# A change to a kernel

A Trainium2 kernel in raw Bass. Each change is traced through the code before it is run; then its result is given, and at the end why.

## The inputs

From the reference program:

~~~python
kernel_name = 'mk_conv_attn_hybrid_d2_conv_nchw128_r2_78ef41'
_drawn_inputs = setup_inputs
def setup_inputs(seed: int=0):
    np.random.seed(seed)
    _w = jnp.asarray
    def _rec_inputs():
        import jax
        import jax.numpy as jnp
        _gk = jax.random.key(seed)
        x = -0.0005207 + 1.001 * jax.random.normal(jax.random.fold_in(_gk, 1), (4, 64, 32, 32), jnp.float32)
        return x
    x = _rec_inputs()
    def _L0_conv_setup():
        import jax, jax.numpy as jnp
        import numpy as np
        B, C, H, W = (4, 64, 32, 32)
        MEDIA_C = 32
        key = jax.random.key(seed)
        ks = jax.random.split(key, 5)
        return {'x': jax.random.normal(ks[0], (B, C, H, W), dtype=jnp.float32), 'wq': jax.random.normal(ks[1], (MEDIA_C, C), dtype=jnp.float32) * (1.0 / np.sqrt(C)), 'wk': jax.random.normal(ks[2], (MEDIA_C, C), dtype=jnp.float32) * (1.0 / np.sqrt(C)), 'wv': jax.random.normal(ks[3], (MEDIA_C, C), dtype=jnp.float32) * (1.0 / np.sqrt(C)), 'wo': jax.random.normal(ks[4], (C, MEDIA_C), dtype=jnp.float32) * (1.0 / np.sqrt(MEDIA_C))}
    _L0_conv_all = _L0_conv_setup()
    _L0_conv_in = {k: v for k, v in _L0_conv_all.items() if k in ('wq', 'wk', 'wv', 'wo')}
    del _L0_conv_all
    def _L1_attn_setup():
        import jax, jax.numpy as jnp
        import numpy as np
        key = jax.random.key(seed)
        inputs = jax.random.normal(key, (4, 2048, 64), dtype=jnp.float32)
        return {'inputs': inputs}
    _L1_attn_all = _L1_attn_setup()
    _L1_attn_in = {k: v for k, v in _L1_attn_all.items() if k in ()}
    del _L1_attn_all
    def _L1_ffn_setup():
        import jax, jax.numpy as jnp
        import numpy as np
        B, N, D, C, E, K = (8, 4096, 64, 64, 8, 2)
        key = jax.random.key(seed)
        k0, k1, k2 = jax.random.split(key, 3)
        x = jax.random.normal(k0, (B, N, D), dtype=jnp.float32)
        router_w = jax.random.normal(k1, (D, E), dtype=jnp.float32) * 0.05
        router_b = jnp.zeros((E,), dtype=jnp.float32)
        expert_w = jax.random.normal(k2, (E, D, C), dtype=jnp.float32) * (1.0 / np.sqrt(D))
        expert_b = jnp.zeros((E, C), dtype=jnp.float32)
        return {'x': x, 'router_w': router_w, 'router_b': router_b, 'expert_w': expert_w, 'expert_b': expert_b}
    _L1_ffn_all = _L1_ffn_setup()
    _L1_ffn_in = {k: v for k, v in _L1_ffn_all.items() if k in ('router_w', 'router_b', 'expert_w', 'expert_b')}
    del _L1_ffn_all
    return {'x': x, 'L0_conv_wq': _L0_conv_in['wq'], 'L0_conv_wk': _L0_conv_in['wk'], 'L0_conv_wv': _L0_conv_in['wv'], 'L0_conv_wo': _L0_conv_in['wo'], 'L1_ffn_router_w': _L1_ffn_in['router_w'], 'L1_ffn_router_b': _L1_ffn_in['router_b'], 'L1_ffn_expert_w': _L1_ffn_in['expert_w'], 'L1_ffn_expert_b': _L1_ffn_in['expert_b']}
def setup_inputs(seed=0):
    import zlib
    import numpy as np
    out = dict(_drawn_inputs(seed))
    spreads = {'L1_ffn_router_b': (0.0, 0.1), 'L1_ffn_expert_b': (0.0, 0.274)}
    factors = {}
    for name, (base, spread) in spreads.items():
        noise = np.random.default_rng([zlib.crc32(name.encode()), seed]).standard_normal(out[name].shape)
        drawn = base * np.exp(spread * noise) if base else spread * noise
        out[name] = jnp.asarray(drawn.astype(out[name].dtype))
    for name, factor in factors.items():
        out[name] = (out[name] * factor).astype(out[name].dtype)
    return out
~~~

## The kernel

This version passes the check below. Parts that the changes do not touch are left out, as marked.

~~~python
from contextlib import ExitStack
import concourse.bass as bass
from concourse import mybir
ALU = mybir.AluOpType
ACT = mybir.ActivationFunctionType
AX = mybir.AxisListType
F32 = mybir.dt.float32
F32R = mybir.dt.float32r
F16 = mybir.dt.float16
P = 128
B, C, N, M, E = 4, 64, 1024, 32, 8
CHUNK = 512
T = N // P
EPS = 1e-5
ONE = M
ROW = 3 * M
ROOT_C = float(C) ** 0.5
SHIFT = float(C) / 2
RING = 3
DEEP = 4
# ... lines 21 to 25 left out
HEAD = [("w3", 0), ("q", 0), ("k", 0), ("vx", 0)] + per_tile("mx", 0) + [("q", 1), ("k", 1), ("mr", 0)]
FIRST = [("st0", 0), ("st1", 0), ("mx0", 1), ("st2", 0), ("mx1", 1), ("st3", 0), ("mx2", 1), ("mx3", 1), ("st4", 0),
         ("mx4", 1), ("st5", 0), ("mx5", 1), ("st6", 0), ("mx6", 1), ("st7", 0), ("mx7", 1), ("vx", 1), ("mr", 1),
         ("po", 0)]
SECOND = [("st0", 1), ("st1", 1), ("st2", 1), ("q", 2), ("st3", 1), ("k", 2), ("st4", 1), ("vx", 2), ("st5", 1),
          ("uT", 0), ("st6", 1), ("st7", 1)]
THIRD = [("s0", 0), ("s1", 0), ("po", 1), ("mx0", 2), ("s2", 0), ("mx1", 2), ("s3", 0), ("mx2", 2), ("s4", 0),
         ("mx3", 2), ("s5", 0), ("q", 3), ("uT", 1), ("mx4", 2), ("s6", 0), ("k", 3), ("mx5", 2), ("s7", 0),
         ("mx6", 2), ("mx7", 2), ("vx", 3), ("mr", 2)]
FOURTH = [(f"st{j}", 2) for j in range(6)] + [("wT", 0), ("st6", 2), ("st7", 2), ("rt", 0)]
FIFTH = [("s0", 1), ("s1", 1), ("po", 2), ("mx0", 3), ("s2", 1), ("mx1", 3), ("s3", 1), ("mx2", 3), ("e0", 0),
         ("s4", 1), ("mx3", 3), ("s5", 1), ("uT", 2), ("e1", 0), ("mx4", 3), ("s6", 1), ("mx5", 3), ("e2", 0),
         ("s7", 1), ("mx6", 3), ("mx7", 3), ("e3", 0), ("mr", 3)]
SIXTH = [("st0", 3), ("st1", 3), ("st2", 3), ("st3", 3), ("yT", 0), ("st4", 3), ("st5", 3), ("wT", 1), ("st6", 3),
         ("st7", 3), ("rt", 1)]
SEVENTH = [("s0", 2), ("s1", 2), ("po", 3), ("s2", 2), ("s3", 2), ("e0", 1), ("s4", 2), ("e1", 1), ("s5", 2),
           ("uT", 3), ("e2", 1), ("s6", 2), ("e3", 1), ("s7", 2)]
EIGHTH = [("s0", 3), ("s1", 3), ("s2", 3), ("s3", 3), ("yT", 1), ("s4", 3), ("s5", 3), ("wT", 2), ("s6", 3),
          ("rt", 2), ("s7", 3)]
TAIL = [("e0", 2), ("e1", 2), ("wT", 3), ("e2", 2), ("rt", 3), ("e3", 2), ("e0", 3), ("e1", 3), ("yT", 2),
        ("e2", 3), ("e3", 3)]
ORDER = HEAD + FIRST + SECOND + THIRD + FOURTH + FIFTH + SIXTH + SEVENTH + EIGHTH + TAIL
PLACE = {use: (n % RING, n) for n, use in enumerate(ORDER)}
def chunk(h):
    return slice(h * CHUNK, (h + 1) * CHUNK)
def col(tile):
    return (tile % 2) * CHUNK + (tile // 2) * P
def build(nc, x, wq, wk, wv, wo, rw, rb, ew, eb, out):
    ctx = ExitStack()
    with ctx:
        def sb(name, shape, dt=F32):
            return ctx.enter_context(nc.sbuf_tensor(name, shape, dt))
        def sem(name):
            return ctx.enter_context(nc.semaphore(name))
        def two(name, shape, dt=F32):
            return [sb(f"{name}_{n}", shape, dt) for n in range(2)]
        ident = sb("ident", [P, P])
        ident_h = sb("ident_h", [P, P], F16)
        ident_r = sb("ident_r", [P, P], F32R)
        filler = sb("filler", [P, CHUNK], F16)
        minus_half = sb("minus_half", [P, T])
        shift = sb("shift", [P, 1])
        ramp = sb("ramp", [P, T, E])
        w3 = sb("w3", [ROW, 2, C])
# ... lines 70 to 77 stand in the diff
        e2 = sb("e2", [P, E * C], F32R)
        r_in = sb("r_in", [P, E])
        r12 = sb("r12", [P, 2, E], F32R)
        rb_all = sb("rb_all", [P, E])
        eb_in = sb("eb_in", [T * E, C])
        eb_blk = sb("eb_blk", [T * E, T, C])
        tile_mask = sb("tile_mask", [T * E, T])
        xin = sb("xin", [P, B, N])
        xst = sb("xst", [P, N], F32R)
        qst = two("qst", [P, N], F32R)
        kst = two("kst", [P, N], F32R)
        val = two("val", [P, T, C])
        xt = two("xt", [P, T, C])
        tok1 = two("tok1", [P, T, C])
        u = two("u", [P, T, C])
        zst = two("zst", [P, N], F16)
        zsw = two("zsw", [P, N], F16)
        rsum2 = two("rsum2", [P, T])
        tok2 = two("tok2", [P, T, C])
        wst = two("wst", [P, N], F32R)
# ... lines 98 to 104 stand in the diff
        rinv1 = sb("rinv1", [P, T])
        tdiv = sb("tdiv", [P, T, C])
        stats1 = sb("stats1", [P, T, 6])
        sm1 = sb("sm1", [P, 7, T])
        cen1 = sb("cen1", [P, T, C])
        uhl = sb("uhl", [P, T, 3, C], F16)
        rinv2 = sb("rinv2", [P, T])
        att2 = sb("att2", [P, CHUNK])
# ... lines 113 to 134 left out
        ring = ctx.enter_context(nc.psum_tensor("ring", [P, RING, 2, CHUNK], F32))
        acc1 = ctx.enter_context(nc.psum_tensor("acc1", [P, CHUNK], F32))
        acc2 = ctx.enter_context(nc.psum_tensor("acc2", [P, CHUNK], F32))
        sum2 = [acc2, acc2, acc2, acc1]
        gates_at = [acc1, acc1, acc2, acc2]
        s_fill = sem("ring_filled")
        s_const = sem("const_ready")
        s_filler = sem("filler_ready")
        s_pool = sem("pool_step")
# ... lines 144 to 148 left out
        s_wr1 = sem("weights_rounded")
        s_wts = sem("weights_split")
        s_woT = sem("wo_turned")
        s_wblk = sem("wo_blk_ready")
        s_er = sem("experts_rounded")
        s_es = sem("experts_split")
        s_xr = sem("x_rounded")
        s_xs = sem("x_split")
        s_qr = sem("q_rounded")
        s_kr = sem("k_rounded")
# ... lines 159 to 165 stand in the diff
        s_p1 = sem("probs1_ready")
        s_av1 = sem("agg_summed")
        s_agg = sem("agg_ready")
        s_po = sem("projection_read")
        s_t1 = sem("tok1_step")
        s_tk1 = sem("tok1_ready")
        s_ln1 = sem("ln1_step")
# ... lines 173 to 180 left out
        s_z = sem("z_ready")
# ... lines 182 to 206 left out
        s_prod = sem("prods_ready")
        s_half = sem("prods_used")
        s_tree = sem("tree_step")
        s_tail = sem("last_experts_summed")
        s_tail_v = sem("last_experts_summed_v")
        s_yT = sem("last_y_turned")
        s_y = sem("y_ready")
# ... lines 214 to 221 stand in the diff
            family, at = {"mx": s_mx, "st": s_p1, "s": s_p2, "e": s_prod}[name[:-1]], int(name[-1])
            return family, (T // 2 if name[0] == "e" else T) * b + at + 1
        def filled(engine, name, b):
            buf, n = PLACE[(name, b)]
            engine.wait_ge(s_fill, n + 1)
            return ring[:, buf]
        def flat(buf):
            return buf.rearrange("p a n -> p (a n)")
# ... lines 230 to 240 left out
        def _(sp):
# ... lines 242 to 245 left out
            for n, w in enumerate((wq, wk, wv)):
                sp.dma_start(w3[n * M:(n + 1) * M, :, :], w.unsqueeze(1).to_broadcast([M, 2, C])).then_inc(s_w3, 16)
            sp.wait_ge(s_const, 1)
# ... lines 249 to 254 left out
            sp.dma_start(rb_all[:, :], rb.rearrange("(a e) -> a e", a=1).to_broadcast([P, E])).then_inc(s_ew, 16)
# ... lines 256 to 265 left out
            for half_sum in range(2):
                sp.wait_ge(s_ob, B + half_sum)
                lo, hi = half_sum * CHUNK // 2, (half_sum + 1) * CHUNK // 2
                for h in range(2):
                    sp.dma_start(flat_out[b * C:(b + 1) * C, h * CHUNK + lo:h * CHUNK + hi],
                                 ob[b % 2][h * C:(h + 1) * C, lo:hi]).then_inc(s_out[b % 2], 16)
            sp.wait_ge(s_out[0], 2 * 32)
            sp.wait_ge(s_out[1], 3 * 32)
        @block.gpsimd
        def _(pool):
            pool.memset(wo4[:, :, :], 0.0).then_inc(s_const, 1)
            pool.memset(ident[:, :], 0.0).then_inc(s_pool, 1)
# ... lines 278 to 291 stand in the diff
            for home in range(2):
                pool.memset(gate[home][:, T:2 * T, :], 0.0)
            for e in range(E):
                pool.memset(ramp[:, :, e:e + 1], float(E - e))
            pool.memset(tile_mask[:, :], 1.0).then_inc(s_pool, 1)
            pool.wait_ge(s_pool, 5)
            pool.affine_select(out=tile_mask[:, :], in_=tile_mask[:, :], compare_op=ALU.is_ge, fill=0.0, base=0,
                               pattern=[[-E, T]], channel_multiplier=1).then_inc(s_pool, 1)
            pool.wait_ge(s_pool, 6)
            pool.affine_select(out=tile_mask[:, :], in_=tile_mask[:, :], compare_op=ALU.is_ge, fill=0.0, base=E - 1,
                               pattern=[[E, T]], channel_multiplier=-1).then_inc(s_const, 1)
# ... lines 303 to 306 left out
            def split_x(b):
                pool.wait_ge(s_xr, b + 2)
                first = xst[C:P, :]
                pool.tensor_tensor(first, xin[C:P, b, :], first.bitcast(F32), ALU.subtract).then_inc(s_xs, 1)
                pool.wait_ge(s_xs, b + 2)
            def sum_pair(b, g):
                pool.wait_ge(s_prod, (T // 2) * b + g + 1)
                p = prod[:, g]
                pool.tensor_tensor(half[:, :, :, :], p[:, 0:E // 2], p[:, E // 2:E], ALU.add).then_inc(s_half, 1)
                pool.wait_ge(s_half, (T // 2) * b + g + 1)
                pool.tensor_tensor(quart[:, :, :, :], half[:, 0:E // 4], half[:, E // 4:E // 2], ALU.add).then_inc(s_tree, 1)
                pool.wait_ge(s_tree, ((T // 2) * b + g) * 2 + 1)
                pool.tensor_tensor(ysum[:, 2 * g:2 * g + 2, :], quart[:, 0], quart[:, 1], ALU.add).then_inc(s_tree, 1)
                pool.wait_ge(s_tree, ((T // 2) * b + g) * 2 + 2)
            def residual(b):
                pool.tensor_tensor(yres[:, :, :], ysum[:, :, :], tok2[b % 2][:, :, :], ALU.add).then_inc(s_pool, 1)
                pool.wait_ge(s_pool, 7 + b)
# ... lines 324 to 326 left out
                pool.tensor_tensor(y[:, :, :], yres[:, :, :], ybias[:, :, :], ALU.add).then_inc(s_y, 1)
# ... lines 328 to 331 left out
            pool.wait_ge(s_const, 5)
# ... lines 333 to 347 left out
            for n, g in enumerate(ON_POOL):
                pool.wait_ge(s_prod, (T // 2) * (B - 1) + g + 1)
                pool.tensor_tensor(half[:, :, :, :], prod[:, g, 0:E // 2], prod[:, g, E // 2:E], ALU.add).then_inc(s_half, 1)
                pool.wait_ge(s_half, before_half + n + 1)
                pool.tensor_tensor(quart[:, :, :, :], half[:, 0:E // 4], half[:, E // 4:E // 2], ALU.add).then_inc(s_tree, 1)
                pool.wait_ge(s_tree, before_tree + n + 1)
                pool.tensor_tensor(ysum[:, 2 * g:2 * g + 2, :], quart[:, 0], quart[:, 1], ALU.add).then_inc(s_tail, 1)
                pool.wait_ge(s_tail, n + 1)
        @block.tensor
        def _(pe):
            taken = iter(range(len(ORDER)))
            def take(name, b):
                buf, n = PLACE[(name, b)]
                assert n == next(taken), (name, b)
                if n >= RING:
                    pe.wait_ge(*release(*ORDER[n - RING]))
                return ring[:, buf]
            def project_qk(name, b):
                which = "qk".index(name)
                buf = take(name, b)
                if b:
                    pe.wait_ge(s_xs, b + 2)
                for h in range(2):
                    if b == 0 and which == 0:
                        pe.wait_ge(s_xs, h + 1)
                    rows = xst[:, h * CHUNK:(h + 1) * CHUNK]
                    pe.matmul(buf[0:ROW, h, :], w1[:, which].rearrange("p r m -> p (r m)"), rows, start=True, stop=False)
                    mm = pe.matmul(buf[0:ROW, h, :], w2[:, which].rearrange("p r m -> p (r m)"), rows, start=False, stop=True)
                    if b == 0 and h == 0:
                        mm.then_inc(s_qk0, 1)
                mm.then_inc(s_fill, 1)
            def project_v(b):
# ... lines 380 to 388 stand in the diff
                if tile == 0:
                    pe.wait_ge(s_qs, b + 2)
                    pe.wait_ge(s_ks, b + 2)
                home = b % 2
                for h in range(2):
                    mm = pe.matmul(buf[:, h, :], kst[home][0:ROW, col(tile):col(tile) + P],
                                   qst[home][0:ROW, h * CHUNK:(h + 1) * CHUNK], start=True, stop=True)
                mm.then_inc(s_fill, 1)
# ... lines 397 to 414 stand in the diff
                for h in range(2):
                    mm = pe.matmul(acc[h * C:(h + 1) * C, :], stationary[:, j, :], prob[:, j % DEEP, h * CHUNK:(h + 1) * CHUNK],
                                   start=(j == 0), stop=(j == T - 1))
# ... lines 418 to 423 stand in the diff
                    pe.wait_ge(s_gbs, 1)
                weigh(acc1, val[b % 2], prob1, j, s_p1, s_av1, b)
            def weigh2(b, j):
                if j == 0 and b == 0:
                    pe.wait_ge(s_wblk, 2)
                if j == 0 and b in (1, 2):
                    pe.wait_ge(s_oT, b)
# ... lines 431 to 439 left out
            def project_out(b):
                buf = take("po", b)
# ... lines 442 to 444 left out
                for t in range(4):
                    o = (t % 2) * 2 * (C + 1)
                    mm = pe.matmul(buf[:, t // 2, o:o + 2 * (C + 1)], agg[:, t * P:(t + 1) * P],
                                   wo_blk[:, :, :].rearrange("p h c -> p (h c)"), start=True, stop=True)
                mm.then_inc(s_fill, 1)
            def u_transposed(b):
                buf = take("uT", b)
                pe.wait_ge(s_uh, b + 1)
                pe.wait_ge(s_u, b + 1)
                for which in (1, 0):
                    for tile in range(T):
                        c = col(tile)
                        mm = pe.transpose(buf[:, which, :].bitcast(F16)[:, c:c + P],
                                          uhl[:, tile, which:which + 2, :].rearrange("p a c -> p (a c)"), ident_h[:, :])
                    if which:
                        mm.then_inc(s_uT, 1)
                mm.then_inc(s_fill, 1)
            def scores2(b, j):
                buf = take(f"s{j}", b)
                if j == 0:
                    pe.wait_ge(s_z, 2 * (b + 1))
                straight, swapped = zst[b % 2], zsw[b % 2]
                z = straight[:, col(j):col(j) + P]
                for h in range(2):
                    pe.matmul(buf[:, h, :], z, straight[:, h * CHUNK:(h + 1) * CHUNK], start=True, stop=False)
                    mm = pe.matmul(buf[:, h, :], z, swapped[:, h * CHUNK:(h + 1) * CHUNK], start=False, stop=True)
                mm.then_inc(s_fill, 1)
            def y_transposed(b):
# ... lines 473 to 475 left out
                for t in range(4):
                    mm = pe.transpose(buf[:, 0, t * P:(t + 1) * P], y_flat[:, t * P:(t + 1) * P], ident[:, :])
                mm.then_inc(s_fill, 1)
            def att2_transposed(b):
                pe.wait_ge(s_att2, b + 1)
                for t in range(4):
                    mm = pe.transpose(sum2[b][:, t * P:(t + 1) * P], att2[:, t * P:(t + 1) * P], ident[:, :])
                mm.then_inc(s_o, 1)
            def w_transposed(b):
                buf = take("wT", b)
                for h in range(2):
                    pe.wait_ge(s_w, 2 * b + h + 1)
                    for tile in range(h, T, 2):
                        c = col(tile)
                        mm = pe.transpose(flat(buf)[:, c:c + P], wdup[:, tile].rearrange("p a c -> p (a c)"), ident[:, :])
                    mm.then_inc(s_fill if h else s_wT, 1)
            def route(b):
# ... lines 493 to 496 left out
                for tile in range(T):
                    toks = wst[b % 2][:, col(tile):col(tile) + P]
                    mm = pe.matmul(buf[:, 0, tile * 2 * E:(tile + 1) * 2 * E], toks, r12[:, :, :].rearrange("p a e -> p (a e)"),
                                   start=True, stop=True)
                mm.then_inc(s_fill, 1)
            def experts(b, g):
                buf = take(f"e{g}", b)
                for h in range(2):
                    toks = wst[b % 2][:, col(2 * g + h):col(2 * g + h) + P]
                    pe.matmul(buf[:, h, :], toks, e1[:, :], start=True, stop=False)
                    mm = pe.matmul(buf[:, h, :], toks, e2[:, :], start=False, stop=True)
                mm.then_inc(s_fill, 1)
            def gates_transposed(b):
# ... lines 510 to 514 left out
                pe.transpose(gates_at[b][:, 0:P], gate[b % 2][:, :, :].rearrange("p t e -> p (t e)"), ident[:, :]).then_inc(s_gT, 1)
# ... lines 516 to 519 left out
            def keep_clock(n, bank=acc1):
                for _ in range(n):
# ... lines 522 to 524 left out
            buf = take("w3", 0)
            pe.wait_ge(s_const, 2)
            pe.wait_ge(s_w3, 3 * 16)
            pe.transpose(buf[:, 0, 0:ROW], w3[:, :, :].rearrange("p a c -> p (a c)"), ident[0:ROW, 0:ROW]).then_inc(s_fill, 1)
            keep_clock(2)
            pe.wait_ge(s_wts, 3)
# ... lines 531 to 533 left out
            for tile in range(T):
                max_scores(0, tile)
                if tile >= RING - 1:
                    keep_clock(2)
            pe.wait_ge(s_wol, 2 * 16)
            pe.transpose(acc2[:, 0:C], wo4[:, :, :].rearrange("p a m -> p (a m)"), ident[0:C, 0:C]).then_inc(s_woT, 1)
# ... lines 540 to 542 left out
            max_row(0)
# ... lines 544 to 565 left out
            max_row(1)
# ... lines 567 to 608 left out
            for b in (2, 3):
# ... lines 610 to 639 left out
                max_row(b)
# ... lines 641 to 713 left out
            for t in SUM_ORDER:
                part_sum = (acc1, acc2)[t // 2][:, t % 2 * P:(t % 2 + 1) * P]
                pe.matmul(part_sum, tok2[(B - 1) % 2][:, 2 * t:2 * t + 2, :].rearrange("p h c -> p (h c)"), ident[:, :],
# ... lines 717 to 719 left out
                if t in ON_POOL or t == ON_VECTOR:
# ... lines 721 to 724 left out
                    mm = pe.matmul(part_sum, ysum[:, 2 * t:2 * t + 2, :].rearrange("p h c -> p (h c)"), ident[:, :],
                                   start=False, stop=True)
                else:
                    pe.wait_ge(s_prod, (T // 2) * (B - 1) + t + 1)
                    for e in range(E):
                        mm = pe.matmul(part_sum, prod[:, t, e].rearrange("p h c -> p (h c)"), ident[:, :],
                                       start=False, stop=(e == E - 1))
                mm.then_inc(s_yT, 1)
            assert next(taken, None) is None
        @block.scalar
        def _(act):
            def round_x(b):
                act.wait_ge(s_x[b], 32)
                act.activation(xst[:, :], xin[:, b, :], ACT.Copy).then_inc(s_xr, 1)
            def round_q(b):
                act.activation(qst[b % 2][0:ROW, :], flat(filled(act, "q", b))[0:ROW, :], ACT.Copy).then_inc(s_qr, 1)
            def round_k(b):
# ... lines 742 to 757 stand in the diff
                act.activation(prob2[:, j % DEEP, :], flat(filled(act, f"s{j}", b)), ACT.Exp, bias=shift[:, :],
                               accum_out=rsum2[b % 2][:, j:j + 1]).then_inc(s_p2, 1)
            def copy_agg(b):
                act.wait_ge(s_av1, b + 1)
                act.activation(agg[:, :], acc1[:, :], ACT.Copy).then_inc(s_agg, 1)
            def copy_att2(b):
                act.wait_ge(s_av2, b + 1)
                act.activation(att2[:, :], sum2[b][:, :], ACT.Copy).then_inc(s_att2, 1)
            def copy_high(b):
                act.wait_ge(s_un, b + 1)
                act.activation(uhl[:, :, 2, :], u[b % 2][:, :, :], ACT.Copy).then_inc(s_uh, 1)
            def stack_swapped(b):
                buf, _ = PLACE[("uT", b)]
                act.wait_ge(s_uT, b + 1)
                act.activation(zsw[b % 2][:, :], ring[:, buf, 1, :].bitcast(F16), ACT.Copy).then_inc(s_z, 1)
            def round_w(b):
                buf, used = PLACE[("wT", b)]
                for h in range(2):
                    if h:
                        act.wait_ge(s_fill, used + 1)
                    else:
                        act.wait_ge(s_wT, b + 1)
                    act.activation(wst[b % 2][:, h * CHUNK:(h + 1) * CHUNK], ring[:, buf, h, :], ACT.Copy).then_inc(s_wr, 1)
# ... lines 781 to 783 left out
            def copy_gates(b):
                act.wait_ge(s_gT, b + 1)
                act.activation(gate_t[:, :], gates_at[b][0:T * E, 0:P], ACT.Copy).then_inc(s_gt, 1)
            def copy_bias(b):
# ... lines 788 to 790 left out
                act.activation(ybias[:, :, :].rearrange("p t c -> p (t c)"), gates_at[b][:, :], ACT.Copy).then_inc(s_gbs, 1)
            def result(b):
                buf = filled(act, "yT", b)
                if b >= 2:
                    act.wait_ge(s_out[b % 2], 32)
                act.activation(ob[b % 2][:, :], buf[:, 0, :], ACT.Copy).then_inc(s_ob, 1)
            act.wait_ge(s_x[0], 32)
            for h in range(2):
                act.activation(xst[:, chunk(h)], xin[:, 0, chunk(h)], ACT.Copy).then_inc(s_xr, 1)
# ... lines 800 to 806 stand in the diff
                    if h == 0:
                        act.wait_ge(s_qk0, 1 if name == "q" else 2)
                    else:
                        act.wait_ge(s_fill, used + 1)
                    act.activation(dst[0:ROW, chunk(h)], ring[0:ROW, k, h, :], ACT.Copy).then_inc(s_rounded, 1)
            act.wait_ge(s_const, 3)
            values(0)
# ... lines 814 to 820 stand in the diff
            act.activation(e1[:, :], e_in[:, :, :].rearrange("p e c -> p (e c)"), ACT.Copy).then_inc(s_er, 1)
            act.activation(r12[:, 0, :], r_in[:, :], ACT.Copy).then_inc(s_er, 1)
            for j in range(4, T):
# ... lines 824 to 830 stand in the diff
            round_q(2)
            exp1(1, 3)
            round_k(2)
            exp1(1, 4)
            copy_high(0)
            values(2)
            round_x(3)
# ... lines 838 to 852 left out
            values(3)
            for b in (2, 3):
                if b == 3:
# ... lines 856 to 859 left out
                    copy_gates(0)
                    exp2(1, 3)
                    copy_bias(0)
                    exp2(1, 4)
                    copy_high(2)
                    exp2(1, 5)
                    stack_swapped(2)
# ... lines 867 to 873 stand in the diff
                        result(0)
                    if j == 5:
                        round_w(b - 2)
                gap_exp(b - 2)
            exp2(2, 0)
            copy_agg(3)
            exp2(2, 1)
# ... lines 881 to 908 left out
            for half_sum in range(2):
                act.wait_ge(s_yT, 2 * (half_sum + 1))
                cols = slice(half_sum * CHUNK // 2, (half_sum + 1) * CHUNK // 2)
                act.activation(ob[b % 2][:, cols], (acc1, acc2)[half_sum][:, 0:CHUNK // 2], ACT.Copy).then_inc(s_ob, 1)
        @block.vector
        def _(dve):
            def wide(a, n):
                return a.unsqueeze(2).to_broadcast([P, T, n])
            def split_q(b):
                dve.wait_ge(s_qr, b + 2)
                lo = qst[b % 2][M:2 * M, :]
                dve.tensor_tensor(lo, flat(filled(dve, "q", b))[M:2 * M, :], lo.bitcast(F32), ALU.subtract).then_inc(s_qs, 1)
            def split_k(b):
# ... lines 922 to 940 stand in the diff
                r4 = rinv1[:, :].rearrange("p (a t) -> p a t", a=2).unsqueeze(3)
                dve.reciprocal(r4, po[:, :, :, C:C + 1]).then_inc(s_t1, 1)
                dve.wait_ge(s_t1, b + 1)
# ... lines 944 to 950 stand in the diff
                ln = Steps(dve, s_ln, 3, b)
                for tile in range(T):
                    last = dve.bn_stats(stats[:, tile, :], tok[:, tile, :])
                ln.then(last)
                mean_e, var_e, mean_o, var_o = (stats[:, :, k] for k in (1, 2, 4, 5))
                dve.tensor_tensor(sm[:, 0, :], mean_e, mean_o, ALU.subtract)
                dve.scalar_tensor_tensor(out=sm[:, 4, :], in0=var_e, scalar=C * EPS, in1=var_o, op0=ALU.add, op1=ALU.add)
                ln.then(dve.tensor_tensor(sm[:, 1, :], mean_e, mean_o, ALU.add))
                dve.scalar_tensor_tensor(out=sm[:, 5, :], in0=sm[:, 0, :], scalar=C / 4.0, in1=sm[:, 0, :],
                                         op0=ALU.mult, op1=ALU.mult)
                ln.then(dve.tensor_scalar(sm[:, 6, :], sm[:, 1, :], -ROOT_C / 2, None, ALU.mult))
                ln.end()
                dve.tensor_tensor(sm[:, 2, :], sm[:, 4, :], sm[:, 5, :], ALU.add).then_inc(s_ve, 1)
                dve.scalar_tensor_tensor(out=cen[:, :, :], in0=tok[:, :, :], scalar=ROOT_C, in1=wide(sm[:, 6, :], C),
                                         op0=ALU.mult, op1=ALU.add).then_inc(s_cen, 1)
# ... lines 966 to 969 left out
            def normalize1(b):
# ... lines 971 to 973 left out
                dve.tensor_tensor(own[:, :, :], cen1[:, :, :], wide(sm1[:, 3, :], C), ALU.mult).then_inc(s_un, 1)
# ... lines 975 to 977 left out
                dve.tensor_tensor(uhl[:, :, 1, :], own[:, :, :], uhl[:, :, 0, :], ALU.subtract).then_inc(s_u, 1)
            def stack_u(b):
                buf = filled(dve, "uT", b)
                dve.tensor_copy(zst[b % 2][:, :], buf[:, 0, :].bitcast(F16)).then_inc(s_z, 1)
            def tokens2(b):
# ... lines 983 to 986 left out
                dve.tensor_tensor(odiv[:, :, :], sum2[b][:, :].rearrange("p (t c) -> p t c", c=C), wide(rinv2[:, :], C),
                                  ALU.mult).then_inc(s_oT, 1)
# ... lines 989 to 991 left out
                dve.tensor_tensor(tok2[b % 2][:, :, :], odiv[:, :, :], tok1[b % 2][:, :, :], ALU.add).then_inc(s_tk2, 1)
            def normalize2(b):
                dve.wait_ge(s_cen2, b + 1)
                dve.wait_ge(s_rs2, b + 1)
                for h in range(2):
                    tiles = slice(h, T, 2)
                    shape = [P, T // 2, 2, C]
                    dve.tensor_tensor(wdup[:, tiles, :, :], cen2[:, tiles, :].unsqueeze(2).to_broadcast(shape),
                                      sm2[:, 3, tiles].unsqueeze(2).unsqueeze(3).to_broadcast(shape), ALU.mult).then_inc(s_w, 1)
            def split_w(b):
                buf, _ = PLACE[("wT", b)]
                for h in range(2):
                    dve.wait_ge(s_wr, 2 * b + h + 1)
                    lo = wst[b % 2][C:P, h * CHUNK:(h + 1) * CHUNK]
                    dve.tensor_tensor(lo, ring[C:P, buf, h, :], lo.bitcast(F32), ALU.subtract).then_inc(s_ws, 1)
            def top2(b):
                buf = filled(dve, "rt", b)
                own = gate[b % 2]
                parts = buf[:, 0, 0:2 * T * E].rearrange("p (t a e) -> p t a e", a=2, e=E)
                dve.tensor_tensor(lg_1[:, :, :], parts[:, :, 0, :],
                                  rb_all[:, :].unsqueeze(1).to_broadcast([P, T, E]), ALU.add).then_inc(s_lg1, 1)
                dve.wait_ge(s_lg1, b + 1)
                dve.tensor_tensor(lg[:, :, :], parts[:, :, 1, :], lg_1[:, :, :], ALU.add).then_inc(s_lg, 1)
# ... lines 1015 to 1020 left out
                dve.tensor_tensor(gm[:, 2, :], top8[:, :, 1], top8[:, :, 0], ALU.subtract).then_inc(s_gap, 1)
                both = lg[:, :, :].unsqueeze(1).to_broadcast([P, 2, T, E])
                top.then(dve.tensor_tensor(cand[:, :, :, :], both, top8[:, :, 0:2].rearrange("p t n -> p n t").unsqueeze(3)
                                           .to_broadcast([P, 2, T, E]), ALU.is_equal))
                top.then(dve.tensor_tensor(cand[:, :, :, :], cand[:, :, :, :],
                                           ramp[:, :, :].unsqueeze(1).to_broadcast([P, 2, T, E]), ALU.mult))
                top.then(dve.tensor_reduce(gm[:, 0, :], cand[:, 0, :, :], AX.X, ALU.max))
                top.then(dve.tensor_tensor(pick1[:, :, :], cand[:, 0, :, :], wide(gm[:, 0, :], E), ALU.is_equal))
                dve.scalar_tensor_tensor(out=cand2[:, :, :], in0=pick1[:, :, :], scalar=-2.0 * E, in1=cand[:, 1, :, :],
                                         op0=ALU.mult, op1=ALU.add)
                dve.wait_ge(s_eg, b + 1)
                top.then(dve.tensor_scalar(gm[:, 4, :], gm[:, 3, :], 1.0, None, ALU.add))
# ... lines 1033 to 1035 left out
                top.then(dve.tensor_tensor(gm[:, 6, :], gm[:, 3, :], gm[:, 5, :], ALU.mult))
                dve.tensor_tensor(pick2[:, :, :], pick2[:, :, :], wide(gm[:, 6, :], E), ALU.mult)
                top.then(dve.tensor_tensor(pick1[:, :, :], pick1[:, :, :], wide(gm[:, 5, :], E), ALU.mult))
                top.end()
                dve.tensor_tensor(own[:, 0:T, :], pick1[:, :, :], pick2[:, :, :], ALU.add).then_inc(s_gate, 1)
            def weigh_experts(b, g):
                buf = filled(dve, f"e{g}", b)
                if g == 0:
                    dve.wait_ge(s_gate, b + 1)
                if b:
                    dve.wait_ge(s_half, (T // 2) * (b - 1) + g + 1)
                gates = gate[b % 2][:, 2 * g:2 * g + 2, :].unsqueeze(3).to_broadcast([P, 2, E, C])
                dve.tensor_tensor(prod[:, g].rearrange("p e h c -> p h e c"), buf.rearrange("p h (e c) -> p h e c", c=C),
                                  gates, ALU.mult).then_inc(s_prod, 1)
# ... lines 1050 to 1056 stand in the diff
                lo = xst[C:P, chunk(h)]
                dve.tensor_tensor(lo, xin[C:P, 0, chunk(h)], lo.bitcast(F32), ALU.subtract).then_inc(s_xs, 1)
            split_x0(0)
            buf = filled(dve, "w3", 0)
# ... lines 1061 to 1068 stand in the diff
                k, _ = PLACE[(name, 0)]
                for h in range(2):
# ... lines 1071 to 1077 stand in the diff
            split_q(1)
            max_row(0)
            split_k(1)
            dve.wait_ge(s_woT, 1)
            for h in range(2):
                dve.memset(wo_blk[h * C + ONE:h * C + ONE + 1, h, C:C + 1], 1.0)
                dve.tensor_copy(wo_blk[h * C:(h + 1) * C, h, 0:C], acc2[h * C:(h + 1) * C, 0:C]).then_inc(s_wblk, 1)
# ... lines 1085 to 1090 stand in the diff
            stats_of_1(0)
# ... lines 1092 to 1097 stand in the diff
            dve.tensor_tensor(r12[:, 1, :], r_in[:, :], r12[:, 0, :].bitcast(F32), ALU.subtract).then_inc(s_es, 1)
            dve.wait_ge(s_const, 5)
            dve.tensor_tensor(eb_blk[:, :, :], eb_in[:, :].unsqueeze(1).to_broadcast([T * E, T, C]),
                              tile_mask[:, :].unsqueeze(2).to_broadcast([T * E, T, C]), ALU.mult).then_inc(s_es, 1)
            stack_u(0)
            tokens1(1)
            row_max(2, 0)
            stats_of_1(1)
            row_max(2, 1)
            row_max(2, 2)
            normalize1(1)
            row_max(2, 3)
            split_q(3)
            stack_u(1)
            row_max(2, 4)
            split_k(3)
            row_max(2, 5)
# ... lines 1115 to 1120 stand in the diff
            normalize2(0)
            split_w(0)
            top2(0)
            tokens1(2)
            stats_of_1(2)
            row_max(3, 0)
            row_max(3, 1)
            normalize1(2)
            row_max(3, 2)
            weigh_experts(0, 0)
            row_max(3, 3)
            stack_u(2)
            weigh_experts(0, 1)
            row_max(3, 4)
            row_max(3, 5)
            weigh_experts(0, 2)
            row_max(3, 6)
            row_max(3, 7)
            negate_max(3)
            weigh_experts(0, 3)
            max_row(3)
# ... lines 1142 to 1172 left out
            dve.tensor_reduce(ysum[:, 2 * t:2 * t + 2, :], prod[:, t].rearrange("p e h c -> p h c e"), AX.X,
                              ALU.add).then_inc(s_tail_v, 1)
_INS = ["x", "L0_conv_wq", "L0_conv_wk", "L0_conv_wv", "L0_conv_wo", "L1_ffn_router_w", "L1_ffn_router_b",
        "L1_ffn_expert_w", "L1_ffn_expert_b"]
def kernel(**inputs):
# ... lines 1178 to 1183 left out
    for name in _INS:
        a = _np.ascontiguousarray(inputs[name])
        arrays[f"in_{name}"] = a
        args.append(nc.dram_tensor(f"in_{name}", a.shape, _mybir.dt.from_np(a.dtype), kind="ExternalInput").ap())
    shape = inputs["x"].shape
    args.append(nc.dram_tensor("out_0", shape, _mybir.dt.float32, kind="ExternalOutput").ap())
    build(nc, *args)
    return _run(nc, [arrays], core_ids=[0]).results[0]["out_0"]
~~~

## The check

Each version is built for the chip and then run in the instruction-level simulator with its race detector on. The run must end, and the outputs must be finite and agree with the reference within bounds. A version can fail by a data race, a semaphore race, a deadlock, NaN or inf, wrong values, a read of memory that it has not written, or a refusal by the build. The simulator fills memory that was never written with NaN and refuses most reads of bytes that still belong to an earlier tile.

## Change 1, to the kernel above

~~~diff
--- before.py
+++ after.py
@@ -70,8 +70,7 @@
         wo4 = sb("wo4", [C, 4, M])
         w1 = sb("w1", [P, 2, 3, M], F32R)
         w2 = sb("w2", [P, 2, 3, M], F32R)
-        vx1 = sb("vx1", [P, M + C], F32R)
-        vx2 = sb("vx2", [P, M + C], F32R)
+        vx = sb("vx", [P, M + C + M], F32R)
         wo_blk = sb("wo_blk", [P, 2, C + 1])
         e_in = sb("e_in", [P, E, C])
         e1 = sb("e1", [P, E * C], F32R)
@@ -98,7 +97,9 @@
         gate = two("gate", [P, 2 * T, E])
         ob = two("ob", [P, CHUNK])
         rowmax = sb("rowmax", [P, T])
-        nmax = sb("nmax", [P, T, ROW + 2], F32R)
+        nmax = sb("nmax", [P, ROW + 2 * T], F32R)
+        own_tile = sb("own_tile", [P, T])
+        vpart = sb("vpart", [P, T, M])
         prob1 = sb("prob1", [P, DEEP, N])
         prob2 = sb("prob2", [P, DEEP, N])
         agg = sb("agg", [P, CHUNK])
@@ -159,7 +160,8 @@
         s_qk0 = sem("chunk_projected")
         s_qs = sem("q_split")
         s_ks = sem("k_split")
-        s_vx = sem("v_and_x_ready")
+        s_vx = sem("v_part_and_x_ready")
+        s_v = sem("v_ready")
         s_mx = sem("rowmax_ready")
         s_nm = sem("negmax_split")
         s_mrow = sem("maxrow_ready")
@@ -214,8 +216,8 @@
         s_ob = sem("out_ready")
         s_out = [sem(f"out_stored{home}") for home in range(2)]
         def release(name, b):
-            table = {"w3": (s_wts, 3), "q": (s_qs, b + 2), "k": (s_ks, b + 2), "vx": (s_vx, 2 * b + 2),
-                     "mr": (s_mrow, 2 * b + 2), "po": (s_po, b + 1), "uT": (s_z, 2 * b + 2),
+            table = {"w3": (s_wts, 3), "q": (s_qs, b + 2), "k": (s_ks, b + 2), "vx": (s_v, b + 1),
+                     "mr": (s_mrow, b + 1), "po": (s_po, b + 1), "uT": (s_z, 2 * b + 2),
                      "wT": (s_ws, 2 * b + 2), "rt": (s_lg, b + 1), "yT": (s_ob, b + 1)}
             if name in table:
                 return table[name]
@@ -278,14 +280,14 @@
             pool.wait_ge(s_pool, 1)
             pool.affine_select(out=ident[:, :], in_=ident[:, :], compare_op=ALU.not_equal, fill=1.0, base=0,
                                pattern=[[-1, P]], channel_multiplier=1).then_inc(s_const, 1)
-            pool.memset(nmax[:, :, :].bitcast(F32), 0.0)
+            pool.memset(nmax[:, :].bitcast(F32), 0.0)
             for home in range(2):
                 pool.memset(val[home][:, :, M + 1:C], 0.0)
                 pool.memset(val[home][:, :, ONE:ONE + 1], 1.0).then_inc(s_pool, 1)
             pool.wait_ge(s_pool, 3)
-            pool.memset(qst[0][ROW:ROW + 2, :].bitcast(F32), 1.0).then_inc(s_pool, 1)
+            pool.memset(qst[0][ROW:ROW + 2 * T, :].bitcast(F32), 1.0).then_inc(s_pool, 1)
             pool.wait_ge(s_pool, 4)
-            pool.memset(qst[1][ROW:ROW + 2, :].bitcast(F32), 1.0).then_inc(s_const, 1)
+            pool.memset(qst[1][ROW:ROW + 2 * T, :].bitcast(F32), 1.0).then_inc(s_const, 1)
             pool.wait_ge(s_const, 3)
             pool.memset(wo_blk[:, :, :], 0.0).then_inc(s_const, 1)
             pool.memset(minus_half[:, :], -0.5)
@@ -380,9 +382,8 @@
                 buf = take("vx", b)
                 for tile in range(T):
                     toks = xst[:, col(tile):col(tile) + P]
-                    o = (tile % 4) * (M + C)
-                    pe.matmul(buf[:, tile // 4, o:o + M + C], toks, vx1[:, :], start=True, stop=False)
-                    mm = pe.matmul(buf[:, tile // 4, o:o + M + C], toks, vx2[:, :], start=False, stop=True)
+                    o = (tile % 4) * P
+                    mm = pe.matmul(buf[:, tile // 4, o:o + P], toks, vx[:, :], start=True, stop=True)
                 mm.then_inc(s_fill, 1)
             def max_scores(b, tile):
                 buf = take(f"mx{tile}", b)
@@ -397,18 +398,15 @@
             def max_row(b):
                 buf = take("mr", b)
                 pe.wait_ge(s_nm, 2 * (b + 1))
-                for tile in range(T):
-                    c = col(tile)
-                    mm = pe.matmul(flat(buf)[0:ROW + 2, c:c + P], nmax[:, tile, :], ident_r[:, :], start=True, stop=True)
-                mm.then_inc(s_fill, 1)
+                pe.matmul(buf[0:ROW + 2 * T, 0, 0:P], nmax[:, :], ident_r[:, :], start=True, stop=True).then_inc(s_fill, 1)
             def scores1(b, j):
                 buf = take(f"st{j}", b)
                 if j == 0:
-                    pe.wait_ge(s_mrow, 2 * (b + 1))
+                    pe.wait_ge(s_mrow, b + 1)
                 home = b % 2
                 for h in range(2):
-                    mm = pe.matmul(buf[:, h, :], qst[home][0:ROW + 2, col(j):col(j) + P],
-                                   kst[home][0:ROW + 2, h * CHUNK:(h + 1) * CHUNK], start=True, stop=True)
+                    mm = pe.matmul(buf[:, h, :], qst[home][0:ROW + 2 * T, col(j):col(j) + P],
+                                   kst[home][0:ROW + 2 * T, h * CHUNK:(h + 1) * CHUNK], start=True, stop=True)
                 mm.then_inc(s_fill, 1)
             def weigh(acc, stationary, prob, j, s_p, s_sum, b):
                 pe.wait_ge(s_p, T * b + j + 1)
@@ -418,6 +416,8 @@
                 if j == T - 1:
                     mm.then_inc(s_sum, 1)
             def weigh1(b, j):
+                if j == 0:
+                    pe.wait_ge(s_v, b + 1)
                 if j == 0 and b:
                     pe.wait_ge(s_agg, b)
                 if j == 0 and b == 3:
@@ -742,16 +742,13 @@
                 act.activation(kst[b % 2][0:ROW, :], flat(filled(act, "k", b))[0:ROW, :], ACT.Copy).then_inc(s_kr, 1)
             def values(b):
                 buf = filled(act, "vx", b)
-                b4 = buf[:, :, 0:4 * (M + C)].rearrange("p a (t c) -> p a t c", c=M + C)
-                act.activation(val[b % 2][:, :, 0:M].rearrange("p (a t) c -> p a t c", a=2), b4[:, :, :, 0:M],
-                               ACT.Copy).then_inc(s_vx, 1)
+                b4 = buf[:, :, :].rearrange("p a (t c) -> p a t c", c=P)
+                act.activation(vpart[:, :, :].rearrange("p (a t) c -> p a t c", a=2), b4[:, :, :, 0:M],
+                               ACT.Copy)
                 if b >= 2:
                     act.wait_ge(s_tk1, b - 1)
                 act.activation(xt[b % 2][:, :, :].rearrange("p (a t) c -> p a t c", a=2), b4[:, :, :, M:M + C],
                                ACT.Copy).then_inc(s_vx, 1)
-            def max_row(b):
-                buf = filled(act, "mr", b)
-                act.activation(kst[b % 2][ROW:ROW + 2, 0:CHUNK], buf[ROW:ROW + 2, 0, :], ACT.Copy).then_inc(s_mrow, 1)
             def exp1(b, j):
                 act.activation(prob1[:, j % DEEP, :], flat(filled(act, f"st{j}", b)), ACT.Exp).then_inc(s_p1, 1)
             def exp2(b, j):
@@ -800,7 +797,7 @@
             buf = filled(act, "w3", 0)
             for r in range(3):
                 act.activation(w1[:, :, r, :], buf[:, 0, 0:2 * M].rearrange("p (a m) -> p a m", a=2), ACT.Copy).then_inc(s_wr1, 1)
-            act.activation(vx1[:, 0:M], buf[:, 0, 2 * M:3 * M], ACT.Copy).then_inc(s_wr1, 1)
+            act.activation(vx[:, 0:M], buf[:, 0, 2 * M:3 * M], ACT.Copy).then_inc(s_wr1, 1)
             for name, dst, s_rounded in (("q", qst[0], s_qr), ("k", kst[0], s_kr)):
                 k, used = PLACE[(name, 0)]
                 for h in range(2):
@@ -814,7 +811,6 @@
             round_x(1)
             round_q(1)
             round_k(1)
-            max_row(0)
             for j in range(4):
                 exp1(0, j)
             act.wait_ge(s_ew, (5 + T) * 16)
@@ -824,7 +820,6 @@
                 exp1(0, j)
             copy_agg(0)
             values(1)
-            max_row(1)
             round_x(2)
             for j in range(3):
                 exp1(1, j)
@@ -867,7 +862,6 @@
                     exp2(1, 6)
                     exp2(1, 7)
                 copy_att2(b - 2)
-                max_row(b)
                 for j in range(T):
                     exp1(b, j)
                     if b == 3 and j == 3:
@@ -922,19 +916,30 @@
                 dve.wait_ge(s_kr, b + 2)
                 lo = kst[b % 2][2 * M:3 * M, :]
                 dve.tensor_tensor(lo, flat(filled(dve, "k", b))[2 * M:3 * M, :], lo.bitcast(F32), ALU.subtract).then_inc(s_ks, 1)
+            def values(b):
+                buf, _ = PLACE[("vx", b)]
+                dve.wait_ge(s_vx, b + 1)
+                b4 = ring[:, buf].rearrange("p a (t c) -> p a t c", c=P)
+                dve.tensor_tensor(val[b % 2][:, :, 0:M].rearrange("p (a t) c -> p a t c", a=2), b4[:, :, :, M + C:P],
+                                  vpart[:, :, :].rearrange("p (a t) c -> p a t c", a=2), ALU.add).then_inc(s_v, 1)
             def row_max(b, tile):
                 dve.tensor_reduce(rowmax[:, tile:tile + 1], flat(filled(dve, f"mx{tile}", b)), AX.X, ALU.max).then_inc(s_mx, 1)
             def negate_max(b):
                 dve.wait_ge(s_mx, T * (b + 1))
-                hi = nmax[:, :, ROW:ROW + 1]
-                rm = rowmax[:, :].unsqueeze(2)
+                hi = nmax[:, ROW:ROW + T]
+                rm = rowmax[:, :]
                 dve.tensor_scalar(hi, rm, -1.0, None, ALU.mult).then_inc(s_nm, 1)
                 dve.wait_ge(s_nm, 2 * b + 1)
-                dve.scalar_tensor_tensor(out=nmax[:, :, ROW + 1:ROW + 2], in0=rm, scalar=-1.0, in1=hi.bitcast(F32),
+                dve.scalar_tensor_tensor(out=nmax[:, ROW + T:ROW + 2 * T], in0=rm, scalar=-1.0, in1=hi.bitcast(F32),
                                          op0=ALU.mult, op1=ALU.subtract).then_inc(s_nm, 1)
             def max_row(b):
                 buf = filled(dve, "mr", b)
-                dve.tensor_copy(kst[b % 2][ROW:ROW + 2, CHUNK:N], buf[ROW:ROW + 2, 1, :]).then_inc(s_mrow, 1)
+                rows = slice(ROW, ROW + 2 * T)
+                shape = [2 * T, 2, T // 2, P]
+                mask = own_tile[rows, :].rearrange("r (g h) -> r h g", h=2)
+                dve.tensor_tensor(kst[b % 2][rows, :].rearrange("r (h g n) -> r h g n", h=2, n=P),
+                                  buf[rows, 0, 0:P].unsqueeze(1).unsqueeze(1).to_broadcast(shape),
+                                  mask.unsqueeze(3).to_broadcast(shape), ALU.mult).then_inc(s_mrow, 1)
             def tokens1(b):
                 buf = filled(dve, "po", b)
                 po = buf[:, :, 0:4 * (C + 1)].rearrange("p a (t c) -> p a t c", c=C + 1)
@@ -944,7 +949,7 @@
                 dve.tensor_tensor(tdiv[:, :, :].rearrange("p (a t) c -> p a t c", a=2), po[:, :, :, 0:C],
                                   r4.to_broadcast([P, 2, 4, C]), ALU.mult).then_inc(s_po, 1)
                 dve.wait_ge(s_po, b + 1)
-                dve.wait_ge(s_vx, 2 * b + 2)
+                dve.wait_ge(s_vx, b + 1)
                 dve.tensor_tensor(tok1[b % 2][:, :, :], tdiv[:, :, :], xt[b % 2][:, :, :], ALU.add).then_inc(s_tk1, 1)
             def norm_stats(tok, s_tok, stats, sm, cen, s_ln, s_ve, s_cen, b):
                 dve.wait_ge(s_tok, b + 1)
@@ -1050,7 +1055,9 @@
             dve.memset(filler[:, :], 1.0).then_inc(s_filler, 1)
             dve.wait_ge(s_const, 2)
             dve.tensor_copy(ident_r[:, :], ident[:, :])
-            dve.tensor_tensor(vx1[:, M:M + C], ident[:, 0:C], ident[:, C:P], ALU.add).then_inc(s_wts, 1)
+            dve.tensor_tensor(vx[:, M:M + C], ident[:, 0:C], ident[:, C:P], ALU.add).then_inc(s_wts, 1)
+            dve.tensor_tensor(own_tile[ROW:ROW + 2 * T, :], ident[ROW:ROW + 2 * T, ROW:ROW + T],
+                              ident[ROW:ROW + 2 * T, ROW + T:ROW + 2 * T], ALU.add)
             dve.memset(shift[:, :], -SHIFT).then_inc(s_shift, 1)
             def split_x0(h):
                 dve.wait_ge(s_xr, h + 1)
@@ -1061,8 +1068,7 @@
             dve.wait_ge(s_wr1, 4)
             dve.tensor_tensor(w2[:, :, :, :], buf[:, 0, 0:2 * M].rearrange("p (a m) -> p a m", a=2).unsqueeze(2)
                               .to_broadcast([P, 2, 3, M]), w1[:, :, :, :].bitcast(F32), ALU.subtract).then_inc(s_wts, 1)
-            dve.memset(vx2[:, M:M + C].bitcast(F32), 0.0)
-            dve.tensor_tensor(vx2[:, 0:M], buf[:, 0, 2 * M:3 * M], vx1[:, 0:M].bitcast(F32), ALU.subtract).then_inc(s_wts, 1)
+            dve.tensor_tensor(vx[:, M + C:P], buf[:, 0, 2 * M:3 * M], vx[:, 0:M].bitcast(F32), ALU.subtract).then_inc(s_wts, 1)
             split_x0(1)
             for name, dst, rows, s_rounded, s_split in (("q", qst[0], slice(M, 2 * M), s_qr, s_qs),
                                                         ("k", kst[0], slice(2 * M, 3 * M), s_kr, s_ks)):
@@ -1071,7 +1077,10 @@
                     dve.wait_ge(s_rounded, h + 1)
                     lo = dst[rows, chunk(h)]
                     dve.tensor_tensor(lo, ring[rows, k, h, :], lo.bitcast(F32), ALU.subtract).then_inc(s_split, 1)
-            for tile in range(T):
+            row_max(0, 0)
+            dve.wait_ge(s_const, 3)
+            values(0)
+            for tile in range(1, T):
                 row_max(0, tile)
             dve.wait_ge(s_const, 4)
             negate_max(0)
@@ -1085,6 +1094,7 @@
             for tile in range(T):
                 row_max(1, tile)
             negate_max(1)
+            values(1)
             dve.tensor_copy(ident_h[:, :], ident[:, :])
             max_row(1)
             tokens1(0)
@@ -1092,6 +1102,7 @@
             split_q(2)
             normalize1(0)
             split_k(2)
+            values(2)
             dve.wait_ge(s_er, 2)
             dve.tensor_tensor(e2[:, :], e_in[:, :, :].rearrange("p e c -> p (e c)"), e1[:, :].bitcast(F32),
                               ALU.subtract).then_inc(s_es, 1)
@@ -1115,6 +1126,7 @@
             row_max(2, 6)
             row_max(2, 7)
             negate_max(2)
+            values(3)
             max_row(2)
             tokens2(0)
             stats_of_2(0)
~~~

### Trace

1. The diff by hunk.
   - SBUF: `vx1` and `vx2` become `vx` [128, 128]. `nmax` shrinks to [128, 112]. `own_tile` [128, 8] and `vpart` [128, 8, 32] are new.
   - Semaphores: `s_v` is new, and `s_vx` now counts one per batch.
   - `release`: "vx" goes to `(s_v, b + 1)` and "mr" to `(s_mrow, b + 1)`.
   - Pool: the `qst` ones cover rows 96:112, and the `nmax` memset is reshaped.
   - PE: `project_v` issues one matmul per tile into 128 columns. `max_row` is one matmul. `scores1` contracts 112 rows. `weigh1` waits on `s_v`.
   - ACT: `values` writes `vpart` and `xt`; `max_row` is removed.
   - DVE: `values` is new. `negate_max`, `max_row` and the `tokens1` wait change, and `own_tile` and the low part of `vx` are built. Four `values` calls are placed.

2. Space falls: per partition 768 bytes become 512 and 3136 become 448, while 32 + 1024 are added.

3. Is all of `vx` written before PE reads it? Columns 0:32 come from ACT, the fourth `s_wr1` increment (three from the `r` loop, then this). Columns 32:96 are the first `s_wts`. Columns 96:128 are the third, issued after `dve.wait_ge(s_wr1, 4)`. The "vx" 0 use is n = 3 and takes the slot of "w3", whose release is `(s_wts, 3)`. That covers every column.

4. Does the value arithmetic still hold? `xst` holds the rounded part in rows 0:64 and the remainder in 64:128, and `w3` is duplicated over both halves. The output columns are x·wv_hi (0:32), x itself (32:96) and x·wv_lo (96:128). `o = (tile % 4) * P` ends at 512, exactly one bank. Each tile is a lone start/stop group on its own columns; the Trainium skill (PSUM) says a starting matmul clears bits, not data, so neighbouring results stay. DVE adds `b4[..., 96:128]` (PSUM) to `vpart` (SBUF), one PSUM input, with tile = a·4 + t on both sides. The sum is v.

5. Can DVE read `vpart` too soon? Its write has no increment, but the next ACT instruction, the `xt` copy, increments `s_vx`, and the ScalarE queue is strict FIFO by the skill. `dve.wait_ge(s_vx, b + 1)` therefore covers both, and ACT has left the ring slot before DVE reads those banks. The slot is released only by DVE's `s_v`.

6. Can ACT overwrite `vpart` before DVE has read it?
   - b=1: ACT waits for the "vx" 1 fill. PE had to take ("mx2", 0), three places after ("vx", 0), which needs `s_v` ≥ 1.
   - b=2: ("vx", 2) follows ("st0", 1), three places after ("vx", 1), so `s_v` ≥ 2.
   - b=3: ("st6", 1) follows ("vx", 2) by three places and precedes ("vx", 3), so `s_v` ≥ 3.
   
   All overwrites are ordered.

7. `val` now has DVE as writer. For b=2 it overwrites `val[0]`, read by `weigh1(0, ·)`. `tokens1(0)` precedes it on DVE and waits for the "po" 0 fill, which needs `agg` and hence `s_av1`. For b=3, `tokens1(1)` does the same for `val[1]`. The Pool constants in columns 32:64 are covered by `dve.wait_ge(s_const, 3)`: Pool reaches the third increment after waiting `s_pool` ≥ 3, past both homes. PE reads after `s_v`.

8. Does waiting on `s_v` close a cycle?
   - b=0: DVE runs `row_max(0, 0)`, then `values(0)`. ("mx0", 0) takes the slot of "q" and ("mx1", 0) that of "k"; only ("mx2", 0) waits for `s_v` 1. ACT's `values(0)` needs the "vx" 0 fill and `s_const` 3, neither behind this.
   - b=1: DVE waits after `negate_max(1)`. ACT reaches `values(1)` after `copy_agg(0)`, which needs `weigh1(0, 7)`. "mr" 1 takes "st7" 0's slot and "po" 0 that of "mx7" 1. The first use wanting `s_v` 2 is ("st0", 1), after "po" 0, whose `agg` already implies the copy.
   - b=2: DVE waits after `normalize1(0)` and `split_k(2)`. ACT's `values(2)` follows `copy_high(0)`, fed by that normalization, and needs `s_tk1` 1 from `tokens1(0)`. ("vx", 2) takes "st3" 1's slot, freed by ACT's earlier `exp1(1, 3)`. `s_v` 3 is first wanted at ("st6", 1).
   - b=3: ("vx", 3) takes "s7" 0's slot. "mr" 2 needs `s_nm` 6, issued before the DVE wait; ("st1", 2) wants `s_v` 4. ACT calls `values(3)` before its `for b in (2, 3)` loop. The ACT lines just before that call are left out; nothing printed makes them depend on DVE's `values(3)`.

9. Is the mask right? For row 96+i, `ident[96:112, 96:104]` gives 1 where t = i, and `ident[96:112, 104:112]` where t = i − 8. So `own_tile[96+i, t]` is 1 when i mod 8 = t. Both inputs start at partition 96, one quadrant. DVE waited `s_const` 2 beforehand, so `ident` is complete.

10. Is the new `max_row` right? The matmul gives row 96+t = high part of tile t and 104+t = low part. The output view `(h g n)` puts h·512 + g·128, and the mask view `(g h)` makes tile 2g + h; `col(2g + h)` is the same address. For tile 5: h=1, g=2, column 768 both ways. Each column of `kst` holds its own high and low parts and fourteen zeros, and `qst` holds sixteen rows of ones. The sum is the former two-row shift. The PSUM rows are finite, because `nmax` columns 0:96 are zeroed and 96:112 written. Shapes are [16, 2, 4, 128], with one PSUM and one SBUF input.

11. `own_tile` carries no increment. Its reader waits on a fill that follows `s_nm`, incremented by later DVE instructions in the same strict FIFO, so the write is complete. `nmax` reuse: `negate_max(b + 1)` comes after DVE `max_row(b)`, which waited for PE's fill.

12. `kst` rows 96:112 for b=2 and 3 overwrite what `scores1(b-2)` read. `tokens1(0)` and `tokens1(1)` stand earlier on DVE and imply those reads have ended. The `qst` ones for both homes precede `s_const` 3, or make it, while DVE's `s_const` 4 wait precedes `negate_max(0)` and so every `scores1`.

13. Counts: `s_mrow` rises one per batch, and `release`, `scores1` and the writer agree. `s_vx` is one per batch in `tokens1` and `values`. `s_v` has a single incrementing engine. `row_max(0, 0)` plus `range(1, T)` makes eight `s_mx`, matching `T * (b + 1)`.

14. Weighing: no printed line leaves a fault open. The riskiest access is ACT's rewrite of the single `vpart`, closed by the ring releases through `s_v` (("mx2", 0), ("st0", 1), ("st6", 1)). Next is the DVE wait in `values(1)`, which ACT satisfies before PE needs it. The forecast is that the version passes.

Verdict before the run: it passes the check (chance of passing: 90 in 100).

### Result

The version passed the check. It also gave the right result on a Trainium2 chip.

## Why change 1 passed

A near version failed with a data race:

~~~text
PsumBankConflict: PSUM bank conflict (core 0): DVE READ(ring) and the earlier Activation READ(ring) both use PSUM bank 0, partitions 0-31, and nothing orders them: the earlier instruction is Activation instruction #12 and engine DVE is only synchronized with Activation instructions through #11.
Prior Instruction I-1370 : ACT Activation out=[dt.float32@xt_0_set:[[512, 128], [1, 512]]] in=[dt.float32@ring_set+32:[[3072, 128], [128, 8], [1, 64]], 0, 1, 0] func=ActivationFunctionType.Copy  update:S[v_and_x_ready]++1
[cut]
~~~

From that version to this one:

~~~diff
--- before.py
+++ after.py
@@ -161,7 +161,6 @@
         s_qs = sem("q_split")
         s_ks = sem("k_split")
-        s_v1 = sem("v_first_part")
+        s_vx = sem("v_part_and_x_ready")
         s_v = sem("v_ready")
-        s_vx = sem("v_and_x_ready")
         s_mx = sem("rowmax_ready")
         s_nm = sem("negmax_split")
@@ -218,5 +217,5 @@
         s_out = [sem(f"out_stored{home}") for home in range(2)]
         def release(name, b):
-            table = {"w3": (s_wts, 3), "q": (s_qs, b + 2), "k": (s_ks, b + 2), "vx": (s_vx, b + 1),
+            table = {"w3": (s_wts, 3), "q": (s_qs, b + 2), "k": (s_ks, b + 2), "vx": (s_v, b + 1),
                      "mr": (s_mrow, b + 1), "po": (s_po, b + 1), "uT": (s_z, 2 * b + 2),
                      "wT": (s_ws, 2 * b + 2), "rt": (s_lg, b + 1), "yT": (s_ob, b + 1)}
@@ -365,6 +364,4 @@
                 if n >= RING:
                     pe.wait_ge(*release(*ORDER[n - RING]))
-                    if ORDER[n - RING][0] == "vx":
-                        pe.wait_ge(s_v, ORDER[n - RING][1] + 1)
                 return ring[:, buf]
             def project_qk(name, b):
@@ -748,5 +745,5 @@
                 b4 = buf[:, :, :].rearrange("p a (t c) -> p a t c", c=P)
                 act.activation(vpart[:, :, :].rearrange("p (a t) c -> p a t c", a=2), b4[:, :, :, 0:M],
-                               ACT.Copy).then_inc(s_v1, 1)
+                               ACT.Copy)
                 if b >= 2:
                     act.wait_ge(s_tk1, b - 1)
@@ -922,5 +919,5 @@
             def values(b):
                 buf, _ = PLACE[("vx", b)]
-                dve.wait_ge(s_v1, b + 1)
+                dve.wait_ge(s_vx, b + 1)
                 b4 = ring[:, buf].rearrange("p a (t c) -> p a t c", c=P)
                 dve.tensor_tensor(val[b % 2][:, :, 0:M].rearrange("p (a t) c -> p a t c", a=2), b4[:, :, :, M + C:P],
~~~

The easiest place to break is DVE's `values`, which reads columns `M + C:P` of the "vx" ring slot while ACT copies other columns of it. Disjoint columns do not help: the Trainium skill's PSUM page counts read against read in one bank and quadrant as a collision. The message applies the same rule.

The line that keeps it right is `dve.wait_ge(s_vx, b + 1)`. `s_vx` is raised by the `xt` copy, the second and last ACT read of the slot. The `vpart` copy has no increment, but stands before it on ACT, a strict FIFO queue by the skill.

The near version waited on `s_v1`, raised by the `vpart` copy. The message fits: DVE is synchronized with Activation only through #11, and the open #12 is I-1370, which writes `xt_0` and updates `v_and_x_ready`. Bank 0 is the first half of slot 0, where use 3, ("vx", 0), lands. #11 is likely the `vpart` copy; the DVE instruction is not named beyond READ(ring), likely `values(0)`.

Release now needs only `(s_v, b + 1)`, since DVE's add comes after `s_vx` and so after both ACT reads. The near version waited on both semaphores there, so slot reuse was already covered; the fault was the reader's wait.

The trace in hindsight. The forecast was right. Step 5 decided it: `s_vx` covers both ACT copies and "ACT has left the ring slot before DVE reads those banks", exactly what the near version lacked. Step 14 ranked the `vpart` rewrite as riskiest instead; the near run failed at step 5's place. 

Steps 7, 8 and 12 take "po" to depend on `agg`; the start of `project_out` is partly left out, so its wait was inferred. Step 8's b=3 case also rests on left-out ACT lines, as it says. The pass settles both doubts for the simulator: no race and no deadlock. The right result on the chip is one observed run.

To carry over. When a PSUM slot's readers are split over two engines, check that the second engine waits on the first engine's last read of that bank, not on the instruction that produced its other operand.
